# Causal grouped-query attention, then a top-one mixture-of-experts layer with residuals

A Trainium2 kernel in raw Bass, and a series of changes to it. Each change is traced through the code, then its result is given.

PE projects queries, keys and values in twelve jobs; ACT, DVE and Pool split the queries and keys into three BF16 parts. For each of eight units of one batch and one key group, PE computes 38 score tiles for the row maxima: ACT copies the diagonal ones, Pool masks them, and DVE reduces all. DVE splits the negated maxima into three parts, PE turns them in a 39th tile, and SP writes them into rows of the query operand, so that the scores which PE recomputes reach ACT's exponential already shifted. The tiles of later units are interleaved with the scores and weighted sums of the current one by the letters of `ORDER`, and counted semaphores order the engines. Output projection, normalisation, routing, the shared expert and 23 tiles of routed tokens follow.

## The inputs

The reference program's inputs, by name, type and shape:

~~~text
L0_attn_x: float32 [2, 1024, 256]
L0_attn_Wq: float32 [256, 256]
L0_attn_Wk: float32 [256, 64]
L0_attn_Wv: float32 [256, 64]
L0_attn_Wo: float32 [256, 256]
L0_ffn_router_w: float32 [8, 256]
L0_ffn_gate_up_proj: float32 [8, 256, 1024]
L0_ffn_down_proj: float32 [8, 512, 256]
L0_ffn_shared_gate_w: float32 [256, 512]
L0_ffn_shared_up_w: float32 [256, 512]
L0_ffn_shared_down_w: float32 [512, 256]
~~~

## The kernel

This version passes the check below. Parts that the changes do not touch are left out, as marked.

~~~python
import concourse.bass as bass
from concourse import mybir
from contextlib import ExitStack
F32 = mybir.dt.float32
BF16 = mybir.dt.bfloat16
I32 = mybir.dt.int32
ALU = mybir.AluOpType
ACT = mybir.ActivationFunctionType
AX = mybir.AxisListType
P = 128
B, T, C = 2, 1024, 256
NTOK = B * T
NH, NG, D = 16, 4, 16
HG = NH // NG
NU = B * NG
E, H, I = 8, 256, 512
KC = C // P
NT = NTOK // P
CH = 512
NCH = NTOK // CH
TPC = CH // P
FC = I // P
NQ = T // P
M_ROWS, AL_ROWS = 3, 4
ROW0 = M_ROWS + AL_ROWS
Q_PART = (0, 0, 0, 1, 1, 2)
K_PART = (0, 1, 2, 0, 1, 0)
K_RUNS = ((0, 3), (3, 2), (5, 1))
TH0 = ROW0 + D * len(Q_PART)
SUBS = 32
TH = NQ * (P // SUBS - 1)
KROWS = TH0 + TH
assert KROWS <= P
SCALE = float(D) ** -0.5
EPS = 1e-5
MT = NTOK // P + E - 1
NZ = 4
VW = D + 1
VP = 32
STEP = 3
LOOPS = (NU - 2) // STEP
assert LOOPS * STEP == NU - 2
CF_ID, CF_SEL, CF_IOTA, CF_LE, CF_THR = 0, 128, 256, 264, 328
CF_J = CF_THR + NT
CF_TOK = CF_J + MT
CF_N = CF_TOK + NT
CB_ID, CB_TRI, CB_ONE = 0, 128, 256
CB_N = 384
def row_max_tiles():
    beside = []
    for qi in range(1, NQ):
        w = min(qi, 4) * P
        per = 4 * P // w if w != 3 * P else 1
        beside += [(qi, h, per, 0, w, LEFT) for h in range(0, HG, per)]
        if qi > 4:
            w = (qi - 4) * P
            per = 4 * P // w if w != 3 * P else 1
            beside += [(qi, h, per, 4 * P, w, RIGHT) for h in range(0, HG, per)]
    tiles, n = [], len(beside) - 1
    for qi in range(NQ):
        tiles.append((qi, 0, HG, qi * P, P, DIAG))
        tiles += beside[n * qi // NQ:n * (qi + 1) // NQ]
    return tiles + beside[n:]
def prob_group(s):
    tiles = []
    for j in range(4):
        if s <= j:
            tiles.append((j, 0, j, s, s == 0, s == j))
        else:
            qi, i, at = NQ - 1 - j, s - j - 1, NQ - 2 - 2 * j
            kb = i if i < at else qi if i == at else i - 1
            tiles.append((j, 1, qi, kb, i == 0, s == GROUPS - 1))
    return sorted(tiles, key=lambda tile: tile[2] != tile[3])
def first_tiles(n):
    lots, i = len(JOBS) - FIRST_A, n - FIRST_A
    return range(i * (NA - 1) // lots, (i + 1) * (NA - 1) // lots)
LEFT, RIGHT, DIAG = range(3)
JOBS = [(c, k) for c in (0, 1) for k in (0, 2)] + [(0, 1), (1, 1)] + [(c, k) for c in (2, 3) for k in (0, 2)] + [
    (2, 1), (3, 1)]
NJ = len(JOBS)
UNIT0_JOBS = 4
FIRST_A = 8
LEAD, AHEAD = 2, 14
BEHIND, ND = 4, 2
A_TILES = row_max_tiles()
NA = len(A_TILES) + 1
BESIDE = NA - 1 - NQ
LEAD_BESIDE = sum(tile[5] != DIAG for tile in A_TILES[:LEAD])
GROUPS = 9
SB = 3
LONG, SHORT = "SMSMSMWMSM", "SMSMSMWMS"
ORDER = (SHORT, LONG) * 4 + ("SMSMSMWS",)
assert GROUPS % STEP == 0 and sum(o.count("M") for o in ORDER) == NA
def max_index(u, t, last=False):
    if t == NA - 1:
        return u * NA + NA - 1 if last else (u + 1) * NA + LEAD - 1
    if isinstance(u, int) and u == 0:
        return t
    return u * NA + (t - 1 if t < LEAD else t)
def max_stream(u):
    own = [(u, t) for t in range(NA - 1)]
    if u == 0:
        return own
    return own[:LEAD] + [(u - 1, NA - 1)] + own[LEAD:] + ([(u, NA - 1)] if u == NU - 1 else [])
def is_diag(t):
    return t < NA - 1 and A_TILES[t][5] == DIAG
def reduce_order(u):
    own, late = max_stream(u), []
    out = []
    for at, (v, t) in enumerate(own):
        if is_diag(t):
            late.append((at + BEHIND, (v, t)))
        else:
            out.append((v, t))
        while late and late[0][0] <= at:
            out.append(late.pop(0)[1])
    assert not late
    return out
FREED_BY_ACT = [is_diag(t) for u in range(NU) for _, t in max_stream(u)]
def freed(i):
    n = sum(FREED_BY_ACT[:i + 1])
    return i + 1 - n, n
def layer(nc, x_d, xT_d, wq_d, wk_d, wv_d, wo_d, rt_d, gu_d, dn_d, sg_d, su_d, sd_d, cf_d, cb_d, al_d, one_d, zero_d, thq_d, thk_d,
          out_d):
    with ExitStack() as ctx:
        def sb(name, shape, dt=F32):
            return ctx.enter_context(nc.sbuf_tensor(name, shape, dt))
        def sem(name):
            return ctx.enter_context(nc.semaphore(name))
        qparts_d = nc.dram_tensor("qparts", [3, NU * HG * D, T], BF16, kind="Internal").ap()
        kparts_d = nc.dram_tensor("kparts", [3, NU * D, T], BF16, kind="Internal").ap()
        yT_d = nc.dram_tensor("yT", [2, 4, VP, B * NH, P], F32, kind="Internal").ap()
        rden_d = nc.dram_tensor("rden", [B, 2, 4, NH, P], F32, kind="Internal").ap()
        xs_d = nc.dram_tensor("xs", [MT * P, C + 1], F32, kind="Internal").ap()
        acc_d = nc.dram_tensor("acc", [NTOK + NZ, C], F32, kind="Internal").ap()
        ps = ctx.enter_context(nc.psum_tensor("ps", [P, 8, 512], F32))
        wgu = sb("wgu", [P, E * KC * 2 * I])
        qk_or_dn = sb("qk_or_dn", [P, E * FC * H])
        qk16 = qk_or_dn[:, :].bitcast(BF16)
        Q6 = [qk16[:, i * HG * T:(i + 1) * HG * T].rearrange("p (h t) -> p h t", h=HG) for i in range(STEP)]
        k_at = STEP * HG * T
        K6 = [qk16[:, k_at + i * T:k_at + (i + 1) * T] for i in range(STEP)]
        wdn = qk_or_dn
        wsg = sb("wsg", [P, KC, I])
# ... lines 145 to 152 left out
        V_all = sb("V_all", [P, NU, NQ, VW])
        Vs = sb("Vs", [P, STEP, NQ, VP])
        yU = sb("yU", [P, 2, 512])
        wq = yU[:, 0, :].rearrange("p (k n) -> p k n", k=KC)
# ... lines 157 to 214 left out
        def hidden_part(c, f):
            return hT0 if f == 0 and c % 2 else hT[:, f, :]
# ... lines 217 to 250 left out
        S_QK = 16 * (2 + len(Q_PART) + len(K_RUNS))
        def a_bank(u, t):
            if u == 0 and t < NA - 1:
                return t % 3
            return (0, 1, 7)[max_index(u, t, u == NU - 1) % 3]
        def turn_count(u, last=False):
            return NU * BESIDE + NU if last else (u + 1) * BESIDE + u + 1 + LEAD_BESIDE
        block = ctx.enter_context(nc.Block())
        @block.sync
        def _(sp):
            def wait_for(sem, value):
                sp.wait_ge(sem, value)
                sp.sem_inc(s_seen, 1)
            def load_unit(u, i):
                load_unit_head(u, i)
                load_unit_q(u, i)
                load_unit_k(u, i)
            def load_unit_head(u, i):
                sp.dma_start(Q6[i][0:M_ROWS, :, :].rearrange("p h t -> p (h t)"), zero_d).then_inc(s_qk[i], 16)
                sp.dma_start(K6[i][M_ROWS:ROW0, :], al_d[bass.ds(u * AL_ROWS, AL_ROWS), :]).then_inc(s_qk[i], 16)
            def load_unit_q(u, i):
                for s, part in enumerate(Q_PART):
                    r = ROW0 + s * D
                    sp.dma_start(Q6[i][r:r + D, :, :], qparts_d[part, bass.ds(u * HG * D, HG * D), :]
                                 .rearrange("(h d) t -> d h t", h=HG)).then_inc(s_qk[i], 16)
            def load_unit_k(u, i):
                for s, n in K_RUNS:
                    r = ROW0 + s * D
                    sp.dma_start(K6[i][r:r + n * D, :], kparts_d[0:n, bass.ds(u * D, D), :]).then_inc(s_qk[i], 16)
            def store_y(u, bank):
                wait_for(s_yev, u * 2 + (bank + 1 + 2))
                sp.dma_start(yT_d[bank].rearrange("j d h t -> (j d) h t")[:, bass.ds(u * HG, HG), :],
                             yU[:, bank, :].rearrange("p (h t) -> p h t", h=HG)).then_inc(s_yst[bank], 16)
            def max_rows(u, i, last=False):
                sp.wait_ge(s_amax, turn_count(u, last))
                n = HG * NQ
                for p in range(3):
                    sp.dma_start(Q6[i][p:p + 1, :, :].rearrange("o h t -> o (h t)")
                                 .rearrange("o (a b) -> o a b", a=n),
                                 mrow[p * n:(p + 1) * n, :]).then_inc(s_mrow, 16)
            def load_den(b):
                sp.dma_start(den[:, b * P:(b + 1) * P],
                             yT_d[:, :, D, b * NH:(b + 1) * NH, :].rearrange("a j h t -> (a j) h t")
                             ).then_inc(s_den, 16)
            def store_rden(b):
                sp.wait_ge(s_rd, b + 1)
                sp.dma_start(rden_d[b].rearrange("a j h t -> (a j h) t"),
                             den[:, b * P:(b + 1) * P]).then_inc(s_rds, 16)
                sp.wait_ge(s_rds, 16 * (b + 1))
            def load_yT(c):
                b, n = c // 2, D // KC
                for kc in range(KC):
                    for j in range(TPC):
                        sp.dma_start(yTc[c % 3][:, kc, j * P:(j + 1) * P],
                                     yT_d[c % 2, j, kc * n:(kc + 1) * n, b * NH:(b + 1) * NH, :]
                                     ).then_inc(s_ch[c], 16)
            def load_rden(c):
                sp.dma_start(rdc[c % 2].rearrange("h (j t) -> h j t", j=TPC),
                             rden_d[c // 2, c % 2].rearrange("j h t -> h j t")).then_inc(s_ch[c], 16)
            def step(u, k, last=False, more=True):
                if more:
                    sp.wait_ge(s_pv, u * GROUPS + 3)
                    load_unit(u + 2, (k + 2) % STEP)
                store_y(u, 0)
                if not last:
                    max_rows(u + 1, (k + 1) % STEP, isinstance(u, int) and u == NU - 2)
                store_y(u, 1)
            def load_x(c):
                sp.dma_start(xTc[:, c], xT_d[:, c * CH:(c + 1) * CH].rearrange("(k p) t -> p k t", p=P)
                             ).then_inc(s_xT[c], 16)
# ... lines 321 to 356 left out
            for i in range(3):
                sp.wait_ge(s_pw[i], 16 * NJ // 3)
            max_rows(0, 0)
            with sp.Fori(0, LOOPS, 1) as it:
# ... lines 361 to 384 left out
            def load_tile(j, k):
                sp.dma_start(xs[k], xs_d[bass.ds(j * P, P), :]).then_inc(s_xs[k], 16)
# ... lines 387 to 403 left out
        def _(pe):
            pe.wait_ge(s_wq, 16)
            def job(n):
# ... lines 407 to 412 left out
                for kc in range(KC):
                    w = wq[:, kc, k * P:(k + 1) * P] if k < 2 else wkv[:, kc, :]
                    mm = pe.matmul(ps[:, 4 + n % 4, :], w, xTc[:, c, kc, :], start=kc == 0, stop=kc == KC - 1)
                mm.then_inc(s_prj, 1)
            def values(c):
                pe.wait_ge(s_vT, c + 1)
                if c >= 1:
                    pe.wait_ge(s_vev, c)
                for t in range(TPC):
                    mm = pe.transpose(ps[:, 3, t * NG * D:(t + 1) * NG * D], vT[:, t * P:(t + 1) * P],
                                      cf[NG * D:P, CF_ID + NG * D:CF_ID + P])
                mm.then_inc(s_vps, 1)
            def max_tile(u, k, t):
                bank = a_bank(u, t)
                i = max_index(u, t, u == NU - 1)
                if i >= 3:
                    beside, diag = freed(i - 3)
                    if FREED_BY_ACT[i - 3]:
                        pe.wait_ge(s_dcopy, diag)
                    else:
                        pe.wait_ge(s_amax, beside)
                if t == NA - 1:
                    pe.wait_ge(s_mparts, u + 1)
                    pe.transpose(ps[0:3 * HG * NQ, bank, 0:P // 2].bitcast(BF16),
                                 mparts[:, :, :].rearrange("p a b -> p (a b)"), id16).then_inc(s_aps, 1)
                    return
                qi, h0, nh, k0, w, _ = A_TILES[t]
                for i in range(nh):
                    mm = pe.matmul(ps[:, bank, i * w:(i + 1) * w], Q6[k][0:KROWS, h0 + i, qi * P:(qi + 1) * P],
                                   K6[k][0:KROWS, k0:k0 + w], start=True, stop=True)
                mm.then_inc(s_aps, 1)
            def score(u, s, p):
                k, i = u % STEP, u * (4 * GROUPS) + 4 * s + p
                _, _, qi, kb, _, _ = prob_group(s)[p]
                if s == 0 and p == 0:
                    pe.wait_ge(s_mrow, u * 48 + 48)
                    pe.wait_ge(s_vs, u + 1)
                pe.wait_ge(s_exp, i + 1)
                o = ps[:, 4 + i % SB, :]
                pe.matmul(o, K6[k][0:KROWS, kb * P:(kb + 1) * P], Q6[k][0:KROWS, :, qi * P:(qi + 1) * P],
                          start=True, stop=True).then_inc(s_st, 1)
            def weigh(u, s):
                pe.wait_ge(s_exp, u * (4 * GROUPS) + 4 * s + 4 + SB)
                if s <= 1:
                    pe.wait_ge(s_yev, u * 2 + s + 1)
                if s < GROUPS - 1:
                    pe.wait_ge(s_mask, u * (GROUPS - 1) + s + 1)
                for p, (j, bank, _, kb, begins, ends) in enumerate(prob_group(s)):
                    mm = pe.matmul(ps[32 * j:32 * j + VP, 2 + bank, :], Vs[:, u % STEP, kb, :],
                                   probs[:, 4 * (s % 3) + p, :], start=begins, stop=ends, skip_group_check=True)
                mm.then_inc(s_pv, 1)
            def some(todo, n):
                for v, t in todo[:n]:
                    if t == 0:
                        pe.wait_ge(s_qk[v % STEP], S_QK * (v // STEP + 1))
                    max_tile(v, v % STEP, t)
                del todo[:n]
            def step(u):
                todo = max_stream(u + 1)[AHEAD:] if u + 1 < NU else []
                if u + 2 < NU:
                    todo += max_stream(u + 2)[:AHEAD]
                for s in range(1, GROUPS + 1):
                    at = 0
                    for c in ORDER[s - 1]:
                        if c == "M":
                            some(todo, 1)
                        elif c == "W":
                            weigh(u, s - 1)
                        elif s < GROUPS or u + 1 < NU:
                            score(u + s // GROUPS, s % GROUPS, at)
                            at += 1
                assert not todo
            for n in range(NJ):
                if n == 1:
                    pe.wait_ge(s_w0, 16 * 4)
                job(n)
                if n and JOBS[n - 1][1] == 2:
                    values(JOBS[n - 1][0])
                if n == FIRST_A + 1:
                    pe.wait_ge(s_one, 64 * STEP)
                    pe.wait_ge(s_qk[0], S_QK)
                if n > FIRST_A:
                    for t in first_tiles(n - 1):
                        max_tile(0, 0, t)
            for t in first_tiles(NJ - 1):
                max_tile(0, 0, t)
            some(max_stream(1)[:AHEAD], AHEAD)
            for p in range(4):
                score(0, 0, p)
            for u in range(NU):
                step(u)
            def spread(c):
                pe.wait_ge(s_ch[c], 16 * (KC * TPC + 1))
                if c >= 2:
                    pe.wait_ge(s_yn, c - 1)
                pe.matmul(ps[:, c % 2, :], sel, rdc[c % 2], start=True, stop=True).then_inc(s_rb, 1)
            def project(c):
                pe.wait_ge(s_yn, c + 1)
                for t in range(TPC):
                    n = c * TPC + t
                    at = TPC - 1 - t if c % 2 else t
                    if n >= 2:
                        pe.wait_ge(s_res, n - 1)
# ... lines 516 to 535 left out
            def gate_up(n):
                c, f = n // FC, n % FC
                if n >= 2:
                    pe.wait_ge(s_h, n - 1)
                for w, bank, done in ((wsg, 0, s_g), (wsu, 1, s_u)):
                    for kc in range(KC):
                        mm = pe.matmul(ps[:, bank + 2 * (n % 2), :], w[:, kc, f * P:(f + 1) * P],
                                       x1T[:, kc, c * CH:(c + 1) * CH], start=kc == 0, stop=kc == KC - 1)
                    mm.then_inc(done, 1)
            def down(c):
                pe.wait_ge(s_h, FC * (c + 1))
                for t in range(TPC):
                    n = c * TPC + t
                    if n >= 2:
                        pe.wait_ge(s_acc, n - 1)
                    for f in range(FC):
                        mm = pe.matmul(ps[:, 4 + n % 2, 0:H], hidden_part(c, f)[:, t * P:(t + 1) * P], wsd[:, f, :],
                                       start=f == 0, stop=f == FC - 1)
                    mm.then_inc(s_dn, 1)
            def rows_T(j):
                k = j % 2
                pe.wait_ge(s_xs[k], (j // 2 + 1) * 16)
                if j >= 1:
                    pe.wait_ge(s_ete, j)
                for kc in range(KC):
                    mm = pe.transpose(ps[:, 6, kc * P:(kc + 1) * P], xs[k][:, kc * P:(kc + 1) * P], idf)
                mm.then_inc(s_et, 1)
# ... lines 563 to 590 left out
            for c in range(NCH):
                if c + 1 < NCH:
                    gate_up(FC * (c + 1))
                    gate_up(FC * (c + 1) + 1)
                else:
                    pe.wait_ge(s_slot, 1)
                    rows_T(0)
# ... lines 598 to 615 left out
            def hidden_T(j):
                k = j % 2
                pe.wait_ge(s_eh, j + 1)
                if j >= 2:
                    pe.wait_ge(s_ehe, j - 1)
                for f in range(FC):
                    mm = pe.transpose(ps[:, 4 + k, f * P:(f + 1) * P], eh[k][:, f * P:(f + 1) * P], idf)
                mm.then_inc(s_eht, 1)
            def expert_down(j):
                pe.wait_ge(s_ehe, j + 1)
                if j >= 1:
                    pe.wait_ge(s_z, j)
                for f in range(FC):
                    mm = pe.matmul(ps[:, 7, 0:H], ehT[j % 2][:, f, :],
                                   wdn[:, bass.ds(experts[j] * (FC * H) + f * H, H)],
                                   start=f == 0, stop=f == FC - 1)
                mm.then_inc(s_ed, 1)
# ... lines 633 to 644 left out
        def _(act):
            def put_values(c):
                act.wait_ge(s_vps, c + 1)
                b = c // 2
                for t in range(TPC):
                    kb = (c % 2) * TPC + t
                    ins = act.activation(V_all[:, b * NG:(b + 1) * NG, kb, 0:D],
                                         ps[:, 3, t * NG * D:(t + 1) * NG * D].rearrange("p (g d) -> p g d", g=NG),
                                         ACT.Copy)
                ins.then_inc(s_vev, 1)
            def copy_diag(u, t, bank):
                n = NQ * u + A_TILES[t][0]
                act.wait_ge(s_aps, max_index(u, t) + 1)
                if A_TILES[t][0] >= ND or not (isinstance(u, int) and u == 0):
                    act.wait_ge(s_dmax, n - (ND - 1))
                act.activation(dg[A_TILES[t][0] % ND], ps[:, bank, :], ACT.Copy).then_inc(s_dcopy, 1)
            later_loads = [(x_all[:], x_d, s_x), (wo[:], wo_d, s_wo), (rt[:], rt_d, s_wo), (wsg[:], sg_d, s_wsh),
                           (wsu[:], su_d, s_wsh), (wsd[:], sd_d, s_wsh)]
            for n in range(NJ):
                c, k = JOBS[n]
                m = P if k < 2 else NG * D
                act.wait_ge(s_prj, n + 1)
                if n >= 3:
                    act.wait_ge(s_pw[n % 3], 16 * (n // 3))
                act.activation(parts0[n % 3][0:m, 0, :], ps[0:m, 4 + n % 4, :], ACT.Copy).then_inc(s_ph, 1)
                i = 2 * (n - FIRST_A - 1)
                for dst, src, done in later_loads[i:i + 2] if i >= 0 else []:
                    act.dma_start(dst, src.rearrange("(k p) n -> p k n", p=P)).then_inc(done, 16)
                if k == 2:
                    if c >= 1:
                        act.wait_ge(s_vps, c)
                    act.activation(vT, ps[NG * D:P, 4 + n % 4, :], ACT.Copy).then_inc(s_vT, 1)
                if n and JOBS[n - 1][1] == 2:
                    put_values(JOBS[n - 1][0])
                if n > FIRST_A:
                    for t in first_tiles(n - 1):
                        if is_diag(t):
                            copy_diag(0, t, a_bank(0, t))
            for t in first_tiles(NJ - 1):
                if is_diag(t):
                    copy_diag(0, t, a_bank(0, t))
            for v, t in max_stream(1)[:AHEAD]:
                if is_diag(t):
                    copy_diag(v, t, a_bank(v, t))
            def weight(u, s, p):
                act.wait_ge(s_st, u * (4 * GROUPS) + 4 * s + p + 1)
                if p == 0:
                    act.wait_ge(s_pv, u * GROUPS + s + 1)
                act.activation(probs[:, 4 * (s % 3) + p, :], ps[:, 4 + (4 * s + p) % SB, :], ACT.Exp, scale=SCALE
                               ).then_inc(s_exp, 1)
            def step(u, like):
                todo = max_stream(like + 1)[AHEAD:] if like + 1 < NU else []
                if like + 2 < NU:
                    todo += max_stream(like + 2)[:AHEAD]
                for s in range(1, GROUPS + 1):
                    at = 0
                    for c in ORDER[s - 1]:
                        if c == "M" and todo:
                            v, t = todo.pop(0)
                            if is_diag(t):
                                copy_diag(u + v - like, t, a_bank(v, t))
                        elif c == "S" and (s < GROUPS or like + 1 < NU):
                            weight(u + s // GROUPS, s % GROUPS, at)
                            at += 1
                    if s == 4:
                        act.wait_ge(s_pv, u * GROUPS + 4 + 3)
                        act.wait_ge(s_yst[0], u * 16 + 16)
                        act.activation(yU[:, 0, :], ps[:, 2, :], ACT.Copy).then_inc(s_yev, 1)
                act.wait_ge(s_pv, u * GROUPS + GROUPS + 3)
                act.wait_ge(s_yst[1], u * 16 + 16)
                act.activation(yU[:, 1, :], ps[:, 3, :], ACT.Copy).then_inc(s_yev, 1)
            for p in range(4):
                weight(0, 0, p)
            with act.Fori(0, LOOPS, 1) as it:
                for k in range(STEP):
                    step(it * STEP + k, k)
            for u in range(LOOPS * STEP, NU):
                step(u, u)
            for c in range(NCH):
                for kc in range(KC):
                    act.wait_ge(s_tp, KC * c + kc + 1)
                    act.activation(x1T[:, kc, c * CH:(c + 1) * CH], ps[:, 4 + kc, :], ACT.Copy).then_inc(s_x1T, 1)
            act.wait_ge(s_rt, 2)
            act.activation(score[:], top[:], ACT.Exp, scale=-1.0).then_inc(s_ez, 1)
            for n in range(NCH * FC):
                act.wait_ge(s_g, n + 1)
                if n >= 2:
                    act.wait_ge(s_h, n - 1)
                act.activation(sG[n % 2], ps[:, 2 * (n % 2), :], ACT.Silu).then_inc(s_sg, 1)
            def rows_T(j):
                k = j % 2
                act.wait_ge(s_et, j + 1)
                if j >= 2:
                    act.wait_ge(s_eu, j - 1)
                act.activation(xsT[k].rearrange("p k t -> p (k t)"), ps[:, 6, 0:C], ACT.Copy).then_inc(s_ete, 1)
                act.activation(tok[:, j:j + 1], xs[k][:, C:C + 1], ACT.Copy).then_inc(s_tok, 1)
            def silu(j):
                k = j % 2
                act.wait_ge(s_eg, j + 1)
                if j >= 2:
                    act.wait_ge(s_eh, j - 1)
                act.activation(esG[k], ps[:, 2 * k, :], ACT.Silu).then_inc(s_es, 1)
            def hidden_T(j):
                k = j % 2
                act.wait_ge(s_eht, j + 1)
                if j >= 2:
                    act.wait_ge(s_ed, j - 1)
                act.activation(ehT[k].rearrange("p f t -> p (f t)"), ps[:, 4 + k, :], ACT.Copy).then_inc(s_ehe, 1)
# ... lines 753 to 762 left out
        def _(dve):
            def reduce_tile(u, t):
                qi, h0, nh, k0, w, kind = A_TILES[t]
                if kind == DIAG:
                    dve.wait_ge(s_dcut, NQ * u + qi + 1)
                    dve.tensor_reduce(mxd[:, :, qi], dg[qi % ND].rearrange("p (h w) -> p h w", h=HG), AX.X, ALU.max
                                      ).then_inc(s_dmax, 1)
                    return
                dve.wait_ge(s_aps, max_index(u, t) + 1)
                o = mx1[:, h0:h0 + nh, qi - 5] if kind == RIGHT else mx0[:, h0:h0 + nh, qi]
                dve.tensor_reduce(o, ps[:, a_bank(u, t), 0:nh * w].rearrange("p (h w) -> p h w", h=nh), AX.X,
                                  ALU.max).then_inc(s_amax, 1)
            for n in range(NJ):
                m = P if JOBS[n][1] < 2 else NG * D
                h, md, rest = parts0[n % 3][0:m, 0, :], parts0[n % 3][0:m, 1, :], rest0[n % 3][0:m, :]
                dve.wait_ge(s_ph, n + 1)
                if n >= 3:
                    dve.wait_ge(s_pl, n - 2)
                dve.tensor_tensor(rest, ps[0:m, 4 + n % 4, :], h, ALU.subtract).then_inc(s_pr, 1)
                dve.wait_ge(s_pr, n + 1)
                dve.tensor_copy(md, rest).then_inc(s_pm, 1)
                if n >= FIRST_A:
                    for i in first_tiles(n):
                        reduce_tile(*reduce_order(0)[i])
            dve.wait_ge(s_vev, NCH)
            dve.memset(credit[:, 0:1], 0.0).then_inc(s_exp, SB)
            dve.memset(credit[:, 1:2], 0.0).then_inc(s_pv, 3)
            dve.memset(credit[:, 2:3], 0.0).then_inc(s_yev, 2)
            dve.memset(credit[:, 3:4], 0.0).then_inc(s_yst[0], 16)
            dve.memset(credit[:, 4:5], 0.0).then_inc(s_yst[1], 16)
            def split_max(u):
                dve.wait_ge(s_amax, freed(max_index(u, NA - 2))[0])
                dve.tensor_tensor(mx0[:, :, 5:NQ], mx0[:, :, 5:NQ], mx1[:], ALU.max).then_inc(s_split, 1)
                dve.wait_ge(s_split, u * 5 + 1)
                dve.wait_ge(s_dmax, (u + 1) * NQ)
                dve.tensor_tensor(mxs, mx0[:], mxd, ALU.max).then_inc(s_split, 1)
                dve.wait_ge(s_split, u * 5 + 2)
                m = mxs.rearrange("p h q -> p (h q)")
                dve.tensor_scalar(mparts[:, 0, :], m, -1.0, None, ALU.mult).then_inc(s_split, 1)
                dve.wait_ge(s_split, u * 5 + 3)
                dve.scalar_tensor_tensor(mrest[:], m, -1.0, mparts[:, 0, :], ALU.mult, ALU.subtract
                                         ).then_inc(s_split, 1)
                dve.wait_ge(s_split, u * 5 + 4)
                dve.tensor_copy(mparts[:, 1, :], mrest[:]).then_inc(s_split, 1)
                dve.wait_ge(s_split, u * 5 + 5)
                dve.tensor_tensor(mparts[:, 2, :], mrest[:], mparts[:, 1, :], ALU.subtract).then_inc(s_mparts, 1)
            def turned_max(u):
                dve.wait_ge(s_aps, max_index(u, NA - 1, u == NU - 1) + 1)
                if u > 0:
                    dve.wait_ge(s_mrow, u * 48)
                dve.tensor_copy(mrow[:], ps[0:3 * HG * NQ, a_bank(u, NA - 1), 0:P // 2].bitcast(BF16)
                                ).then_inc(s_amax, 1)
            dve.wait_ge(s_vinit, 3)
            split_max(0)
            for u in range(1, NU):
                for i, (v, t) in enumerate(reduce_order(u)):
                    if t == NA - 1:
                        turned_max(v)
                    else:
                        reduce_tile(v, t)
                    if i == NA - 1:
                        split_max(u)
            def invert(b):
                dve.wait_ge(s_den, 16 * (b + 1))
                dve.reciprocal(den[:, b * P:(b + 1) * P], den[:, b * P:(b + 1) * P]).then_inc(s_rd, 1)
            invert(0)
            def normalise(c):
                dve.wait_ge(s_rb, c + 1)
                dve.tensor_tensor(yTc[c % 3], yTc[c % 3], ps[:, c % 2:c % 2 + 1, :].broadcast_to([P, KC, CH]), ALU.mult
                                  ).then_inc(s_yn, 1)
            def residual(c):
                for n in range(c * TPC, (c + 1) * TPC):
                    dve.wait_ge(s_op, n + 1)
                    dve.tensor_tensor(x_all[:, n, :], ps[:, 2 + n % 2, 0:C], x_all[:, n, :], ALU.add).then_inc(s_res, 1)
                    dve.wait_ge(s_res, n + 1)
                    dve.bn_stats(bst[:, n, :], x_all[:, n, :]).then_inc(s_bn, 1)
                for i, n in enumerate(range(c * TPC, (c + 1) * TPC)):
                    dve.wait_ge(s_bn, 2 * TPC * c + i + 1)
                    dve.bn_aggr(mv[:, n, :], bst[:, n, :]).then_inc(s_bn, 1)
            def scale_rows(c):
                for n in range(c * TPC, (c + 1) * TPC):
                    ins = dve.tensor_scalar(x_all[:, n, :], x_all[:, n, :], mv[:, n, 0:1], rstd[:, n:n + 1],
                                            ALU.subtract, ALU.mult)
                return ins
            dve.wait_ge(s_x, 16)
            normalise(0)
            for c in range(NCH):
# ... lines 850 to 857 left out
                scale_rows(c).then_inc(s_x1, 1)
            count = [0]
            def chain(ins):
                count[0] += 1
                ins.then_inc(s_rt, 1)
                dve.wait_ge(s_rt, count[0])
            def over_e(ap):
                return ap.rearrange("p (n o) -> p n o", o=1).broadcast_to([P, NT, E])
            iota = cf[:, CF_IOTA:CF_IOTA + E].rearrange("p (o e) -> p o e", o=1).broadcast_to([P, NT, E])
            dve.wait_ge(s_lg, NCH)
            chain(dve.tensor_copy(lg[:, :, :].rearrange("p n e -> p (n e)"), ps[:, 6, 0:NT * E]))
            chain(dve.tensor_reduce(top[:], lg[:], AX.X, ALU.max))
            chain(dve.tensor_tensor(eq[:], lg[:], over_e(top[:]), ALU.is_equal))
            chain(dve.tensor_tensor(eq[:], eq[:], iota, ALU.mult))
            chain(dve.tensor_reduce(first[:], eq[:], AX.X, ALU.min))
            chain(dve.tensor_tensor(oh[:], iota, over_e(first[:]), ALU.is_equal))
            dve.tensor_copy(oh16[:], oh[:]).then_inc(s_oh, 1)
            dve.wait_ge(s_ez, 1)
            chain(dve.tensor_scalar(score[:], score[:], 1.0, None, ALU.add))
            dve.reciprocal(score[:], score[:]).then_inc(s_score, 1)
            def hidden(n):
                c, f = n // FC, n % FC
                dve.wait_ge(s_sg, n + 1)
                dve.wait_ge(s_u, n + 1)
                if f == 0 and c >= 2:
                    dve.wait_ge(s_dn, TPC * (c - 1))
                elif f >= 1 and c >= 1:
                    dve.wait_ge(s_dn, TPC * c)
                dve.tensor_tensor(hidden_part(c, f), sG[n % 2], ps[:, 2 * (n % 2) + 1, :], ALU.mult).then_inc(s_h, 1)
            for n in range(2):
                hidden(n)
# ... lines 889 to 922 left out
            def hidden_rows(j):
                k = j % 2
                dve.wait_ge(s_es, j + 1)
                dve.wait_ge(s_eu, j + 1)
                if j >= 2:
                    dve.wait_ge(s_eht, j - 1)
                dve.tensor_tensor(eh[k], esG[k], ps[:, 2 * k + 1, :], ALU.mult).then_inc(s_eh, 1)
            def add_rows(j):
                k = j % NZ
                dve.wait_ge(s_ed, j + 1)
                dve.wait_ge(s_zin[k], (j // NZ + 1) * 16)
                dve.tensor_tensor(z[k], ps[:, 7, 0:H], z[k], ALU.add).then_inc(s_z, 1)
                dve.wait_ge(s_z, j + 1)
                dve.bn_stats(zst[k][:], z[k]).then_inc(s_zst, 1)
                dve.wait_ge(s_zst, j + 1)
                dve.bn_aggr(zmv[k][:], zst[k][:]).then_inc(s_zmv, 1)
            def finish(j):
                k = j % NZ
                dve.wait_ge(s_zmv, j + 1)
                dve.wait_ge(s_zrs, 2 * j + 2)
                dve.tensor_scalar(z[k], z[k], zmv[k][:, 0:1], zrs[k][:], ALU.subtract, ALU.mult).then_inc(s_fin, 1)
            hidden_rows(0)
            for j in range(MT):
# ... lines 946 to 952 left out
        def _(pool):
            pool.memset(V_all[:, :, :, D:VW], 1.0).then_inc(s_vinit, 1)
            pool.memset(Vs[:], 0.0).then_inc(s_vinit, 1)
            pool.memset(mx0[:, :, 0:1], -3e38).then_inc(s_vinit, 1)
            pool.memset(rows[:, :, 0:C], 0.0).then_inc(s_zero, 1)
            for i in range(NZ):
                pool.memset(rows[:, i::NZ, C:C + 1], float(NTOK + i)).then_inc(s_zero, 1)
            pool.memset(half[:], -0.5).then_inc(s_half, 1)
            zero, least = pool.to_reg(0.0), pool.to_reg(-3e38)
            def cut_diag(u, t):
                n = NQ * u + A_TILES[t][0]
                pool.wait_ge(s_dcopy, n + 1)
                tile = dg[n % ND].rearrange("p (h w) -> p h w", h=HG)
                pool.affine_select(tile, tile, [[0, HG], [-1, P]], ALU.is_ge, least, base=0, channel_multiplier=1
                                   ).then_inc(s_dcut, 1)
            for n in range(NJ):
                m = P if JOBS[n][1] < 2 else NG * D
                pool.wait_ge(s_pm, n + 1)
                pool.tensor_tensor(parts0[n % 3][0:m, 2, :], rest0[n % 3][0:m, :], parts0[n % 3][0:m, 1, :],
                                   ALU.subtract).then_inc(s_pl, 1)
                if n >= FIRST_A:
                    for t in first_tiles(n):
                        if is_diag(t):
                            cut_diag(0, t)
            pool.wait_ge(s_vinit, 3)
            pool.wait_ge(s_vev, NCH)
            def values(u, k):
                pool.tensor_copy(Vs[:, k, :, 0:VW], V_all[:, bass.ds(u, 1), :, :].rearrange("p o n d -> p (o n) d")
                                 ).then_inc(s_vs, 1)
            for u in range(2):
                values(u, u)
            def load_gate_up(e):
                pool.dma_start(wgu[:, e * KC * 2 * I:(e + 1) * KC * 2 * I].rearrange("p (k n) -> p k n", k=KC),
                               gu_d[e].rearrange("(k p) n -> p k n", p=P)).then_inc(s_wgu, 16)
            def zero_slots():
                pool.wait_ge(s_zero, 1 + NZ)
                xs_t = xs_d.rearrange("(n p) c -> p n c", p=P)
                pool.dma_start(xs_t[:, 0:NT, :], rows[:]).then_inc(s_zf, 16)
                pool.dma_start(xs_t[:, NT:MT, :], rows[:, 0:MT - NT, :]).then_inc(s_zf, 16)
                pool.dma_start(acc_d[NTOK:NTOK + NZ, :], rows[0:NZ, 0, 0:C]).then_inc(s_zf, 16)
            def mask_probs(u, s):
                pool.wait_ge(s_exp, u * (4 * GROUPS) + 4 * s + 1 + SB)
                tile = probs[:, 4 * (s % 3), :].rearrange("p (h t) -> p h t", h=HG)
                pool.affine_select(tile, tile, [[0, HG], [1, P]], ALU.is_ge, zero, base=0, channel_multiplier=-1
                                   ).then_inc(s_mask, 1)
            for v, t in max_stream(1)[:AHEAD]:
                if is_diag(t):
                    cut_diag(v, t)
            mask_probs(0, 0)
            for u in range(NU):
                todo = max_stream(u + 1)[AHEAD:] if u + 1 < NU else []
                if u + 2 < NU:
                    todo += max_stream(u + 2)[:AHEAD]
                for s in range(1, GROUPS + 1):
                    at = 0
                    for c in ORDER[s - 1]:
                        if c == "M" and todo:
                            v, t = todo.pop(0)
                            if is_diag(t):
                                cut_diag(v, t)
                        elif c == "S" and (s < GROUPS or u + 1 < NU):
                            if at == 0 and s != GROUPS - 1:
                                mask_probs(u + s // GROUPS, s % GROUPS)
                            at += 1
                    if s == 2 and u + 2 < NU:
                        pool.wait_ge(s_pv, u * GROUPS + 3)
                        values(u + 2, (u + 2) % STEP)
                    if s == 4 and u == 1:
                        zero_slots()
                    if s in (4, 6) and 2 <= u < NU - 2:
                        load_gate_up(2 * u - 4 + s // 6)
            def inverse_root(c, done, value, out_sem, n_out):
                v = slice(c * TPC, (c + 1) * TPC)
                pool.wait_ge(done, value)
                pool.tensor_scalar(rstd[:, v], mv[:, v, 1], EPS, None, ALU.add).then_inc(s_half, 1)
                pool.wait_ge(s_half, n_out)
                pool.tensor_tensor(rstd[:, v], rstd[:, v], half[:, v], ALU.pow).then_inc(out_sem, 1)
# ... lines 1030 to 1035 left out
            for n in range(NT):
                pool.tensor_scalar(rows[:, n, 0:C], x_all[:, n, :], score[:, n:n + 1], None, ALU.mult
                                   ).then_inc(s_xsc, 1)
            for n in range(NT):
                pool.wait_ge(s_xsc, n + 2)
                pool.indirect_dma_start(xs_d, bass.IndirectOffsetOnAxis(ap=slot[:, n:n + 1], axis=0), rows[:, n, :],
                                        None).then_inc(s_sc, 16)
            pool.wait_ge(s_sc, 16 * NT)
            pool.wait_ge(s_accd, 16 * NCH)
            def fetch(j):
                pool.wait_ge(s_tok, j + 1)
                if j >= NZ:
                    pool.wait_ge(s_out[j % NZ], (j // NZ) * 16)
                pool.indirect_dma_start(z[j % NZ], None, acc_d, bass.IndirectOffsetOnAxis(ap=tok[:, j:j + 1], axis=0)
                                        ).then_inc(s_zin[j % NZ], 16)
            def spread_of(j):
                k = j % NZ
                pool.wait_ge(s_zmv, j + 1)
                pool.tensor_scalar(zrs[k][:], zmv[k][:, 1:2], EPS, None, ALU.add).then_inc(s_zrs, 1)
                pool.wait_ge(s_zrs, 2 * j + 1)
                pool.tensor_tensor(zrs[k][:], zrs[k][:], half[:, 0:1], ALU.pow).then_inc(s_zrs, 1)
            def store(j):
                pool.wait_ge(s_fin, j + 1)
                pool.indirect_dma_start(out_d, bass.IndirectOffsetOnAxis(ap=tok[:, j:j + 1], axis=0), z[j % NZ], None
                                        ).then_inc(s_out[j % NZ], 16)
            for j in range(2):
# ... lines 1062 to 1069 left out
def constants():
# ... lines 1071 to 1098 left out
    thq = np.tile(np.where(np.arange(T)[None, :] < at[:, None], -1e37, 0), (1, HG)).astype(bf16)
    return {"cf": cf, "cb": cb, "al": al, "one": one, "zero": zero, "thq": thq, "thk": thk}
def kernel(L0_attn_x, L0_attn_Wq, L0_attn_Wk, L0_attn_Wv, L0_attn_Wo, L0_ffn_router_w, L0_ffn_gate_up_proj,
# ... lines 1102 to 1115 left out
    aps = [nc.dram_tensor(f"in_{n}", a.shape, mybir.dt.from_np(a.dtype), kind="ExternalInput").ap()
           for n, a in arrays.items()]
    out = nc.dram_tensor("out", (NTOK + NZ, C), F32, kind="ExternalOutput").ap()
# ... lines 1119 to 1122 left out
~~~

## The check

Each version is built for the chip and then run in the instruction-level simulator with its race detector on. The run must end, and the outputs must be finite and agree with the reference within bounds. A version can fail by a data race (a PSUM bank conflict among them), a semaphore race, a deadlock, NaN or inf, wrong values, a read of memory that it has not written, or a refusal by the build. The simulator fills memory that was never written with NaN and refuses most reads of bytes that still belong to an earlier tile.

## Change 1, to the kernel above

~~~diff
--- before.py
+++ after.py
@@ -970,10 +970,13 @@
                 pool.wait_ge(s_pm, n + 1)
                 pool.tensor_tensor(parts0[n % 3][0:m, 2, :], rest0[n % 3][0:m, :], parts0[n % 3][0:m, 1, :],
                                    ALU.subtract).then_inc(s_pl, 1)
-                if n >= FIRST_A:
-                    for t in first_tiles(n):
+                if n > FIRST_A:
+                    for t in first_tiles(n - 1):
                         if is_diag(t):
                             cut_diag(0, t)
+            for t in first_tiles(NJ - 1):
+                if is_diag(t):
+                    cut_diag(0, t)
             pool.wait_ge(s_vinit, 3)
             pool.wait_ge(s_vev, NCH)
             def values(u, k):
~~~

The change moves Pool's `cut_diag` calls for unit 0 one projection job later, with the last lot after the job loop. Two things are to be checked: whether every `s_dcut` wait of DVE's job loop is met by a cut that Pool reaches without needing a later `s_pm`, and whether unit 0's diagonal tiles are each cut once, in the order that `s_dcut` counts.

`reduce_order(0)` holds each diagonal tile back by `BEHIND` = 4 places, so it begins with tiles 1, 2, 3, 0, 5, 6, 7, 8, 4. `first_tiles(8)` is `range(0, 9)`, so DVE takes all nine inside job 8. The fourth, tile 0, stands behind `dve.wait_ge(s_dcut, NQ * u + qi + 1)`, a count of 1. Pool at `n` = 8 now only subtracts, because `n > FIRST_A` is false. Its cut of tile 0 comes at `n` = 9, behind `pool.wait_ge(s_pm, n + 1)`, a count of 10.

Jobs 0 to 8 raise `s_pm` nine times. The tenth is job 9's `dve.tensor_copy(md, rest).then_inc(s_pm, 1)`, queued behind job 8's reductions, and the Trainium skill's PSUM page gives VectorE and GpSimdE strict FIFO queues. DVE waits for Pool's cut, and Pool waits for DVE's next job. PE then stops at tile 8, which needs four `s_amax` increments where tiles 1, 2 and 3 gave three.

The ranges 0–8, 9–18, 19–27 and 28–37 cover each diagonal once and in order, so the counting is right; the circle alone halts the kernel.

Verdict: it deadlocks.

Result: the version deadlocked.

~~~text
DeadlockException: Deadlock detected!
simulate(): machine quiescent with 24 timeline(s) still parked — deadlock:
  core 0 I-111: parked on SemWait { wait: SyncWait { sync_type: semaphore, id: 115, ant_name: Some("s_pl"), wait_mode: sem_ge_imm, wait_value: Some(10), wait_reg: None }, receive_overhead_ns: 0 }
  core 0 I-4719: parked on SemWait { wait: SyncWait { sync_type: semaphore, id: 111, ant_name: Some("s_prj"), wait_mode: sem_ge_imm, wait_value: Some(11), wait_reg: None }, receive_overhead_ns: 4 }
  core 0 I-584: parked on DeviceAcquire { device: Engine { engine: PE, component: WAIT_STAGE }, role: OTHER, parts: DeviceParts { mask: 65535, mode: 0 } }
[cut]
~~~

## Change 2, to the kernel above

~~~diff
--- before.py
+++ after.py
@@ -80,8 +80,10 @@
 NJ = len(JOBS)
 UNIT0_JOBS = 4
 FIRST_A = 8
-LEAD, AHEAD = 2, 14
+LEAD, AHEAD = 6, 19
 BEHIND, ND = 4, 2
+SPLITS = 4
+assert SPLITS < LEAD
 A_TILES = row_max_tiles()
 NA = len(A_TILES) + 1
 BESIDE = NA - 1 - NQ
@@ -790,22 +792,24 @@
             dve.memset(credit[:, 2:3], 0.0).then_inc(s_yev, 2)
             dve.memset(credit[:, 3:4], 0.0).then_inc(s_yst[0], 16)
             dve.memset(credit[:, 4:5], 0.0).then_inc(s_yst[1], 16)
-            def split_max(u):
+            m = mxs.rearrange("p h q -> p (h q)")
+            def join_max(u):
                 dve.wait_ge(s_amax, freed(max_index(u, NA - 2))[0])
                 dve.tensor_tensor(mx0[:, :, 5:NQ], mx0[:, :, 5:NQ], mx1[:], ALU.max).then_inc(s_split, 1)
                 dve.wait_ge(s_split, u * 5 + 1)
                 dve.wait_ge(s_dmax, (u + 1) * NQ)
                 dve.tensor_tensor(mxs, mx0[:], mxd, ALU.max).then_inc(s_split, 1)
-                dve.wait_ge(s_split, u * 5 + 2)
-                m = mxs.rearrange("p h q -> p (h q)")
-                dve.tensor_scalar(mparts[:, 0, :], m, -1.0, None, ALU.mult).then_inc(s_split, 1)
-                dve.wait_ge(s_split, u * 5 + 3)
-                dve.scalar_tensor_tensor(mrest[:], m, -1.0, mparts[:, 0, :], ALU.mult, ALU.subtract
-                                         ).then_inc(s_split, 1)
-                dve.wait_ge(s_split, u * 5 + 4)
-                dve.tensor_copy(mparts[:, 1, :], mrest[:]).then_inc(s_split, 1)
-                dve.wait_ge(s_split, u * 5 + 5)
-                dve.tensor_tensor(mparts[:, 2, :], mrest[:], mparts[:, 1, :], ALU.subtract).then_inc(s_mparts, 1)
+            def split_max(u, part):
+                dve.wait_ge(s_split, u * 5 + 2 + part)
+                if part == 0:
+                    dve.tensor_scalar(mparts[:, 0, :], m, -1.0, None, ALU.mult).then_inc(s_split, 1)
+                elif part == 1:
+                    dve.scalar_tensor_tensor(mrest[:], m, -1.0, mparts[:, 0, :], ALU.mult, ALU.subtract
+                                             ).then_inc(s_split, 1)
+                elif part == 2:
+                    dve.tensor_copy(mparts[:, 1, :], mrest[:]).then_inc(s_split, 1)
+                else:
+                    dve.tensor_tensor(mparts[:, 2, :], mrest[:], mparts[:, 1, :], ALU.subtract).then_inc(s_mparts, 1)
             def turned_max(u):
                 dve.wait_ge(s_aps, max_index(u, NA - 1, u == NU - 1) + 1)
                 if u > 0:
@@ -813,15 +817,21 @@
                 dve.tensor_copy(mrow[:], ps[0:3 * HG * NQ, a_bank(u, NA - 1), 0:P // 2].bitcast(BF16)
                                 ).then_inc(s_amax, 1)
             dve.wait_ge(s_vinit, 3)
-            split_max(0)
+            join_max(0)
             for u in range(1, NU):
                 for i, (v, t) in enumerate(reduce_order(u)):
+                    if i < SPLITS:
+                        split_max(u - 1, i)
                     if t == NA - 1:
+                        if v == NU - 1:
+                            join_max(v)
+                            for part in range(SPLITS):
+                                split_max(v, part)
                         turned_max(v)
                     else:
                         reduce_tile(v, t)
-                    if i == NA - 1:
-                        split_max(u)
+                    if i == NA - 1 and u < NU - 1:
+                        join_max(u)
             def invert(b):
                 dve.wait_ge(s_den, 16 * (b + 1))
                 dve.reciprocal(den[:, b * P:(b + 1) * P], den[:, b * P:(b + 1) * P]).then_inc(s_rd, 1)
~~~

The change raises `LEAD` and `AHEAD` and divides `split_max` into `join_max` and four parts, spread over the next unit's first reductions. Two things are to be checked: whether `mxs`, `mrest` and `mparts` are each complete before they are read and read before they are overwritten, and whether `max_index`, `turn_count` and `reduce_order` agree on where the turned tile stands in `s_aps` and `s_amax`.

`join_max(u)` raises `s_split` twice and parts 0 to 2 once each, five per unit. The parts wait for 5u+2 (`mxs` written), 5u+3 (`mparts[:, 0, :]`), 5u+4 (`mrest`) and 5u+5 (`mparts[:, 1, :]`). Part 0's wait precedes the next unit's first reduction, so the reads of `mx0`, `mx1` and `mxd` are over before they are rewritten. Part 2's wait covers the last read of `mxs`. Part 3 raises `s_mparts`, PE's transpose waits for it and raises `s_aps`, and `turned_max(u)` waits for that before any later part rewrites `mrest` or `mparts`. Unit 7 runs its join and parts directly before its own turn. All three buffers hold.

Tiles 0 to 5 of unit 1 have stream indices 38–43, and the turned tile has 44, which is `(u + 1) * NA + LEAD - 1`. Tiles 0 and 4 are diagonal, so `LEAD_BESIDE` is 4 and `turn_count(0)` is 30+1+4 = 35. `reduce_order(1)` begins 1, 2, 3, 0, 5, turned: after unit 0's 30 increments, the turned copy is the 35th. Of unit 1's tiles, part 3 stands behind tiles 1 to 3 alone, which PE issues before the transpose, so no circle forms.

Verdict: it passes the check.

Result: the version passed the check.

## Change 3, on top of change 2

~~~diff
--- before.py
+++ after.py
@@ -80,7 +80,7 @@
 NJ = len(JOBS)
 UNIT0_JOBS = 4
 FIRST_A = 8
-LEAD, AHEAD = 6, 19
+LEAD, AHEAD, FIRST_AHEAD = 6, 19, 13
 BEHIND, ND = 4, 2
 SPLITS = 4
 assert SPLITS < LEAD
@@ -93,6 +93,7 @@
 LONG, SHORT = "SMSMSMWMSM", "SMSMSMWMS"
 ORDER = (SHORT, LONG) * 4 + ("SMSMSMWS",)
 assert GROUPS % STEP == 0 and sum(o.count("M") for o in ORDER) == NA
+assert sum(o.count("M") for o in (LONG,) * GROUPS) == NA + AHEAD - FIRST_AHEAD
 def max_index(u, t, last=False):
     if t == NA - 1:
         return u * NA + NA - 1 if last else (u + 1) * NA + LEAD - 1
@@ -104,6 +105,11 @@
     if u == 0:
         return own
     return own[:LEAD] + [(u - 1, NA - 1)] + own[LEAD:] + ([(u, NA - 1)] if u == NU - 1 else [])
+def unit_tiles(u):
+    tiles = max_stream(u + 1)[AHEAD if u else FIRST_AHEAD:] if u + 1 < NU else []
+    return tiles + (max_stream(u + 2)[:AHEAD] if u + 2 < NU else [])
+def unit_order(u):
+    return (LONG,) * GROUPS if u == 0 else ORDER
 def is_diag(t):
     return t < NA - 1 and A_TILES[t][5] == DIAG
 def reduce_order(u):
@@ -470,12 +476,10 @@
                     max_tile(v, v % STEP, t)
                 del todo[:n]
             def step(u):
-                todo = max_stream(u + 1)[AHEAD:] if u + 1 < NU else []
-                if u + 2 < NU:
-                    todo += max_stream(u + 2)[:AHEAD]
+                todo = unit_tiles(u)
                 for s in range(1, GROUPS + 1):
                     at = 0
-                    for c in ORDER[s - 1]:
+                    for c in unit_order(u)[s - 1]:
                         if c == "M":
                             some(todo, 1)
                         elif c == "W":
@@ -498,7 +502,7 @@
                         max_tile(0, 0, t)
             for t in first_tiles(NJ - 1):
                 max_tile(0, 0, t)
-            some(max_stream(1)[:AHEAD], AHEAD)
+            some(max_stream(1)[:FIRST_AHEAD], FIRST_AHEAD)
             for p in range(4):
                 score(0, 0, p)
             for u in range(NU):
@@ -657,7 +661,7 @@
             def copy_diag(u, t, bank):
                 n = NQ * u + A_TILES[t][0]
                 act.wait_ge(s_aps, max_index(u, t) + 1)
-                if A_TILES[t][0] >= ND or not (isinstance(u, int) and u == 0):
+                if n >= ND:
                     act.wait_ge(s_dmax, n - (ND - 1))
                 act.activation(dg[A_TILES[t][0] % ND], ps[:, bank, :], ACT.Copy).then_inc(s_dcopy, 1)
             later_loads = [(x_all[:], x_d, s_x), (wo[:], wo_d, s_wo), (rt[:], rt_d, s_wo), (wsg[:], sg_d, s_wsh),
@@ -685,7 +689,7 @@
             for t in first_tiles(NJ - 1):
                 if is_diag(t):
                     copy_diag(0, t, a_bank(0, t))
-            for v, t in max_stream(1)[:AHEAD]:
+            for v, t in max_stream(1)[:FIRST_AHEAD]:
                 if is_diag(t):
                     copy_diag(v, t, a_bank(v, t))
             def weight(u, s, p):
@@ -694,18 +698,16 @@
                     act.wait_ge(s_pv, u * GROUPS + s + 1)
                 act.activation(probs[:, 4 * (s % 3) + p, :], ps[:, 4 + (4 * s + p) % SB, :], ACT.Exp, scale=SCALE
                                ).then_inc(s_exp, 1)
-            def step(u, like):
-                todo = max_stream(like + 1)[AHEAD:] if like + 1 < NU else []
-                if like + 2 < NU:
-                    todo += max_stream(like + 2)[:AHEAD]
+            def step(u):
+                todo = unit_tiles(u)
                 for s in range(1, GROUPS + 1):
                     at = 0
-                    for c in ORDER[s - 1]:
+                    for c in unit_order(u)[s - 1]:
                         if c == "M" and todo:
                             v, t = todo.pop(0)
                             if is_diag(t):
-                                copy_diag(u + v - like, t, a_bank(v, t))
-                        elif c == "S" and (s < GROUPS or like + 1 < NU):
+                                copy_diag(v, t, a_bank(v, t))
+                        elif c == "S" and (s < GROUPS or u + 1 < NU):
                             weight(u + s // GROUPS, s % GROUPS, at)
                             at += 1
                     if s == 4:
@@ -717,11 +719,8 @@
                 act.activation(yU[:, 1, :], ps[:, 3, :], ACT.Copy).then_inc(s_yev, 1)
             for p in range(4):
                 weight(0, 0, p)
-            with act.Fori(0, LOOPS, 1) as it:
-                for k in range(STEP):
-                    step(it * STEP + k, k)
-            for u in range(LOOPS * STEP, NU):
-                step(u, u)
+            for u in range(NU):
+                step(u)
             for c in range(NCH):
                 for kc in range(KC):
                     act.wait_ge(s_tp, KC * c + kc + 1)
@@ -1005,17 +1004,15 @@
                 tile = probs[:, 4 * (s % 3), :].rearrange("p (h t) -> p h t", h=HG)
                 pool.affine_select(tile, tile, [[0, HG], [1, P]], ALU.is_ge, zero, base=0, channel_multiplier=-1
                                    ).then_inc(s_mask, 1)
-            for v, t in max_stream(1)[:AHEAD]:
+            for v, t in max_stream(1)[:FIRST_AHEAD]:
                 if is_diag(t):
                     cut_diag(v, t)
             mask_probs(0, 0)
             for u in range(NU):
-                todo = max_stream(u + 1)[AHEAD:] if u + 1 < NU else []
-                if u + 2 < NU:
-                    todo += max_stream(u + 2)[:AHEAD]
+                todo = unit_tiles(u)
                 for s in range(1, GROUPS + 1):
                     at = 0
-                    for c in ORDER[s - 1]:
+                    for c in unit_order(u)[s - 1]:
                         if c == "M" and todo:
                             v, t = todo.pop(0)
                             if is_diag(t):
~~~

The change issues fewer of unit 1's max tiles before the first scores, gives unit 0 an all-`LONG` order, and unrolls ACT's loop over units. Two things are to be checked: whether PE, ACT and Pool take the tiles of `unit_tiles` in one common order that leaves none over, and whether the unrolled `copy_diag` waits on the right `s_aps` and `s_dmax` counts and reads the right bank.

`max_stream(1)` has 39 entries. PE, ACT and Pool each take its first 13, then `unit_tiles(0)`, which is 26+19 = 45 entries; nine `LONG` strings of five M take 45. Units 1 to 5 have 20+19 = 39 entries for the 39 M of `ORDER`, unit 6 has 21 and unit 7 none. Each engine takes one entry per M while any is left, so the lists join into one common stream with nothing over. `LONG` keeps four S and one W. The turned tile of unit 0 is the seventh of the first 13, ahead of the first score's `s_mrow` wait; that of unit 1 is the 33rd M, in `s` = 7, ahead of the scores of `s` = 9.

`copy_diag` now receives the real unit `v`. PE raises `s_aps` once per stream entry, so `max_index(u, t) + 1` counts through this tile, and PE computes its bank by the same `a_bank`. With n = 8v+qi, slot `qi % 2` was last used by diagonal n−2, and `s_dmax` ≥ n−1 covers its reduction. `n >= ND` exempts only the first two uses. DVE reduces diagonal n−2 four entries after it, and diagonal n is at least nine after it, so that wait is met.

Verdict: it passes the check.

Result: the version passed the check.
